# A change to a kernel

A Trainium2 kernel in raw Bass. Each change is traced through the code before it is run; then its result is given, and at the end why.

## The inputs

From the reference program:

~~~python
kernel_name = 'mk_flamingo_gated_d2_seqx_r4_8d3de0'
~~~

The reference program's inputs, by name, type and shape:

~~~text
x: float32 [16, 256, 256]
ctx_1024: float32 [16, 256, 256]
g_xattn: float32 [2]
g_ffn: float32 [2]
L0_xattn_Wq: float32 [256, 256]
L0_xattn_Wk: float32 [256, 256]
L0_xattn_Wv: float32 [256, 256]
L0_ffn_gate_w: float32 [32, 256]
L0_ffn_e_bias: float32 [32]
L0_ffn_up_w: float32 [32, 128, 256]
L0_ffn_down_w: float32 [32, 256, 128]
L0_ffn_shared_up_w: float32 [512, 256]
L0_ffn_shared_down_w: float32 [256, 512]
L1_xattn_wq: float32 [256, 256]
L1_xattn_bq: float32 [256]
L1_xattn_wk: float32 [256, 256]
L1_xattn_bk: float32 [256]
L1_xattn_wv: float32 [256, 256]
L1_xattn_bv: float32 [256]
L1_xattn_wo: float32 [256, 256]
L1_xattn_bo: float32 [256]
L1_ffn_W_fc: float32 [1024, 256]
L1_ffn_W_proj: float32 [256, 1024]
~~~

## The kernel

This version passes the check below. Parts that the changes do not touch are left out, as marked.

~~~python
from contextlib import ExitStack
import numpy as np
import concourse.bass as bass
from concourse import mybir
F32 = mybir.dt.float32
F16 = mybir.dt.float16
I32 = mybir.dt.int32
ALU = mybir.AluOpType
ACT = mybir.ActivationFunctionType
AX_X = mybir.AxisListType.X
P = 128
NB, SEQ, D = 16, 256, 256
DT = D // P
PAIR = 2
T = PAIR * SEQ
TT = T // P
# ... lines 17 to 23 left out
HEADS, HD = 16, 16
# ... lines 25 to 70 left out
class Banks:
    def __init__(self, banks, full, read, steps):
        self.banks, self.full, self.read, self.steps = banks, full, read, list(steps)
    def bank(self, step):
        return self.banks[self.steps.index(step) % len(self.banks)]
    def reader(self, step):
        return self.read[self.steps.index(step) % len(self.banks)]
    def full_at(self, g, step):
        return g * len(self.steps) + self.steps.index(step) + 1
    def read_at(self, g, step, done=1):
        k, n = self.steps.index(step), len(self.banks)
        return HEAD + g * len(range(k % n, len(self.steps), n)) + k // n + done
# ... lines 83 to 107 left out
def by_slot(steps):
    assert len({at for at, _ in steps}) == len(steps)
    return [step for _, step in sorted(steps)]
# ... lines 111 to 158 left out
def build(nc, x, ctx, gates, weights0, weights_r, weights1, consts, ebias, bqk, bv, x_mid, ct_mid, xs, ys, den_mid, out):
    with ExitStack() as whole:
# ... lines 161 to 195 left out
        before = sb("before", [P, GROUPS + 1, EXPERTS], F16, layer0)
# ... lines 197 to 268 left out
        def in_turn(turn, length, steps):
            for at, work, *args in sorted(steps, key=lambda s: s[0]):
# ... lines 271 to 277 left out
        with ExitStack() as first:
# ... lines 279 to 327 left out
            ringf = Banks(psum[2:4], sem("a_front_full"), [sem(f"a_front_read{b}") for b in range(2)],
                          ["k0", "k1", "x0", "x1", "v0", "v1", "q0", "q1"])
# ... lines 330 to 339 left out
            x_high = Signal(sem("a_x_high"), ["x0", "x1"])
# ... lines 341 to 527 left out
            def steps_act(act, g):
                def high_ctx():
                    act.wait_ge(ctx_in, 16 * (g + 1))
                    if g > 0:
                        ringf.wait_full(act, g - 1, "v1")
                        act.wait_ge(ct_out, 16 * g)
                    nc.scalar.activation(ct_hi, ctx_t[:, :, :], ACT.Copy, scale=SX).then_inc(ctx_high.sem, 1)
                def high_x(dt):
                    ringf.wait_full(act, g, f"x{dt}")
                    if g > 0:
                        ringf.wait_full(act, g - 1, "q1")
# ... lines 539 to 547 left out
                def normalise(k):
# ... lines 549 to 551 left out
                    elif g > 0:
                        ringf.wait_full(act, g - 1, "x1")
# ... lines 554 to 1003 left out
                    V.tensor_copy(xt[n % NX][:, 1, :, :].rearrange("p c t -> p (c t)"), turn_bank[1][:, :].bitcast(F16)) \
                     .then_inc(rows_turned[1], 1)
                turned_rows(0)
                for n in range(PAIRS + LAG):
                    if n + 1 < PAIRS:
                        turned_rows(n + 1)
                    if n < PAIRS:
                        dve.wait_ge(relu_done, n + 1)
                        wait(dve, hid_hi_done, n - 1)
                        wait(dve, hid_lo_done, n - 1)
                        V.tensor_tensor(hid[:, n % 2, :], relu[:, n % 2, :], relu[:, n % 2, :], ALU.mult).then_inc(hid_done, 1)
                    if 1 <= n <= PAIRS:
                        m = n - 1
                        dve.wait_ge(hid_hi_done, m + 1)
                        V.tensor_tensor(hid_lo[:, m % NH, :], hid[:, m % 2, :], hid_hi[:, m % NH, :], ALU.subtract) \
                         .then_inc(hid_lo_done, 1)
                    if n >= LAG:
                        tile = 2 * (n - LAG) + 1
                        dve.wait_ge(down_full, tile + 1)
                        wait(dve, stored[tile % NO], 16 * (tile // NO))
                        dve.wait_ge(shared_out, tile // 2 + 1)
                        for h in range(2):
                            ins = V.tensor_scalar(y[:, tile % NO, h, :], y_bank[tile % NY][:, h * D:(h + 1) * D],
                                                  row_share[:, tile // 2 % NS, 1, h:h + 1], None, ALU.mult)
                        ins.then_inc(y_done[1], 1)
                    if 30 <= n < 36:
                        y_rows(n - 30)
                    if n % 8 == 2 and n // 8 < PIECES1:
                        i = n // 8
                        dve.wait_ge(rounded1, i + 1)
                        V.scalar_tensor_tensor(out=w1_lo[:, i * n1:(i + 1) * n1], in0=stage1[i % 2][:, :], scalar=SW,
                                               in1=w1_hi[:, i * n1:(i + 1) * n1], op0=ALU.mult, op1=ALU.subtract) \
                         .then_inc(split1, 1)
            @block.gpsimd
            def _(pool):
                sets = [[pool.alloc_register(f"expert{n}_{i}") for i in range(BATCH_TILES)] for n in range(2)]
                pool.wait_ge(tab_in, 1)
                expert_of = []
                for n in range(PAIRS):
                    if 2 * n % BATCH_TILES == 0:
                        expert_of += entries(pool, 2, 2 * n // BATCH_TILES, sets, EXPERTS - 1)
                    pool.wait_ge(rows_loaded[n % NR], 32 * (n // NR + 1))
                    for j in range(2):
                        wait(pool, y_done[j], n - NS + 1)
                    for j in range(2):
                        ins = nc.gpsimd.tensor_copy(row_share[:, n % NS, j, :].unsqueeze(2),
                                                    rows[n % NR][:, j, :, bass.ds(expert_of[2 * n + j] + D, 1)])
                    ins.then_inc(shared_out, 1)
        layer0.close()
        with ExitStack() as second:
            NXT, NST, NPR, BATCH = 5, 3, 8, 4
            NQ = NB
            x_tok = [sb(f"x1_tok{r}", [P, TT, D], to=second) for r in range(NXT)]
            xn = sb("xn1", [P, TT, D], to=second)
            xn_f = sb("xn1_f", [P, PAIR, D], to=second)
            stats = sb("stats1", [P, TT, 6], to=second)
            moments, moments_f = (sb(f"moments1{n}", [P, TT, 2], to=second) for n in ("", "_f"))
            var_eps, rstd, shift = (sb(f"{n}1", [P, TT], to=second) for n in ("var_eps", "rstd", "shift"))
            var_eps_f, rstd_f, shift_f = (sb(f"{n}1_f", [P, PAIR], to=second) for n in ("var_eps", "rstd", "shift"))
            xt_hi, xt_lo = (sb(f"xt1_{n}", [P, DT, T], F16, second) for n in ("hi", "lo"))
            ct = [sb(f"ct1{p}", [P, 2, DT, T], F16, second) for p in range(2)]
            qk = sb("qk", [P, 2, T], to=second)
            qk_hi, qk_lo = ([sb(f"qk_{n}{p}", [P, 4, T], F16, second) for p in range(2)] for n in ("hi", "lo"))
            v_one = [sb(f"v_one{p}", [P, TT, HEADS, 2 * HD], to=second) for p in range(2)]
            ROLES = 3 * HD
            q_stack, k_stack = ([sb(f"{n}_stack{r}", [P, HEADS // 2, SEQ], F16, second) for r in range(NST)] for n in "qk")
            row_max = [sb(f"row_max{b}", [P, 2, 2, HEADS // 2], to=second) for b in range(PAIR)]
            max_hi, max_lo = (sb(f"max_{n}", [HEADS, SEQ], F16, second) for n in ("hi", "lo"))
            prob = sb("prob", [P, NPR, 2, SEQ], to=second)
            mixed = [sb(f"mixed{b}", [P, 2, 2 * SEQ], to=second) for b in range(PAIR)]
            den = sb("den_rows", [P, 4 * 4 * SEQ // P], to=second)
            den_inv = sb("den_inv", [P, 4 * 4 * SEQ // P], to=second)
            inverse = sb("inverse", [P, 2, 2 * SEQ], to=second)
            att_hi, att_lo = (sb(f"att_{n}", [P, 4, SEQ], F16, second) for n in ("hi", "lo"))
            xf_hi, xf_lo = (sb(f"xf1_{n}", [P, DT, SEQ], F16, second) for n in ("hi", "lo"))
            hid = sb("hid1", [P, 2, 2 * SEQ], to=second)
            hid_hi, hid_lo = (sb(f"hid1_{n}", [P, 2, 2 * SEQ], F16, second) for n in ("hi", "lo"))
            spikes = sb("spikes", [P, 2 * D], to=second)
            LEAST_DRIVE = spike_thresholds()
            heads, pairs = range(HEADS), range(HEADS // 2)
# ... lines 1084 to 1092 stand in the diff
            MIXED = EXP_AT + ROW + 2
            DIVIDE = MIXED + 9
            WO_AT = DIVIDE + 5
            F_AT, UP_AT = WO_AT + 7, WO_AT + 9
            DOWN_LAG = 4
            COUNT_AT = UP_AT + 2 * (UPS - 1) + DOWN_LAG + 1
            FIRED_AT = COUNT_AT + 3
            LAST = FIRED_AT + ROW + 1
            BACK = LAST // TURN
            acc, ubank = psum[0], psum[1]
            firsts = Ring(psum[2:4], sem("c_first_full"), [sem(f"c_first_read{b}") for b in range(2)],
                          [(n, h) for n in range(NQ) for h in heads])
            seconds = Ring(psum[4:6], sem("c_second_full"), [sem(f"c_second_read{b}") for b in range(2)],
                           [(n, h) for n in range(NQ) for h in heads])
            front = Ring(psum[6:7], sem("c_front_full"), [sem("c_front_read")],
                         by_slot([(TURN * g + at, (g, s)) for g in range(GROUPS) for s, at in FRONT.items()]
                                 + [(ROW * n + TURN_AT, (n, "turn")) for n in range(NQ)]))
            tail = Ring(psum[7:8], sem("c_tail_full"), [sem("c_tail_read")],
                        by_slot([(ROW * n + at, (n, s)) for n in range(NQ)
                                 for s, at in [("wo", WO_AT), ("f", F_AT)]
                                 + [(f"up{i}", UP_AT + 2 * i) for i in range(UPS)]]))
            ctx_in = [sem(f"c_ctx_in{p}") for p in range(2)]
            x_in, x_out = ([sem(f"c_x_{n}{r}") for r in range(NXT)] for n in ("in", "out"))
            y_added = [sem(f"c_y_added{tt}") for tt in range(TT)]
            var_done, rsqrt, shifted, normed = (Events(sem(f"c_{n}")) for n in ("var", "rsqrt", "shifted", "normed"))
            var_f, rsqrt_f, shifted_f, normed_f = (Events(sem(f"c_{n}_f")) for n in ("var", "rsqrt", "shifted", "normed"))
            x_high = Events(sem("c_x_high"), DT)
            qk_high, qk_low = (Events(sem(f"c_qk_{n}"), 4) for n in ("high", "low"))
            values = Events(sem("c_values"), TT)
            stacked = [sem(f"c_stacked{r}") for r in range(NST)]
            STACKED = 12 * 16
            max_high, max_done = Events(sem("c_max_high")), Events(sem("c_max_done"))
            max_stacked = sem("c_max_stacked")
            mixing, mix_read = Events(sem("c_mixing"), HEADS // BATCH), Events(sem("c_mix_read"), 2)
            den_in, den_saved, inverse_in = sem("c_den_in"), sem("c_den_saved"), sem("c_inverse_in")
            inverted, att_done, att_high, att_low = (Events(sem(f"c_{n}")) for n in ("inverted", "att", "att_high", "att_low"))
            x_mixed, f_high = Events(sem("c_x_mixed")), Events(sem("c_f_high"))
            hid_done, hid_high, hid_low, down_done = (Events(sem(f"c_{n}"), UPS)
                                                      for n in ("hid", "hid_high", "hid_low", "down"))
            counted, fired = Events(sem("c_counted")), Events(sem("c_fired"))
            preset = sem("c_preset")
            block = second.enter_context(nc.Block())
            def turns(eng, steps_of):
                for t in range(GROUPS + BACK):
                    run(iter(range(TURN)), *[in_turn(back, TURN, steps_of(eng, t - back))
                                             for back in range(BACK, -1, -1) if 0 <= t - back < GROUPS])
            def sequences(g):
                return [(PAIR * g + b, ROW * b) for b in range(PAIR)]
            def x_of(n):
                return x_tok[n // PAIR % NXT][:, 2 * (n % PAIR):2 * (n % PAIR) + 2, :]
            def steps_sp(sp, g):
                def load_ctx(g):
                    if g >= 2:
                        front.wait_full(sp, (g - 2, "v1"))
                    sp.dma_start(ct[g % 2][:, :, :, :].rearrange("p n d t -> p (n d t)"), ct_mid[g]).then_inc(ctx_in[g % 2], 16)
                def load_x(g):
                    wait(sp, x_out[g % NXT], 16 * PAIR * (g // NXT))
                    sp.dma_start(x_tok[g % NXT][:, :, :], x_mid[g]).then_inc(x_in[g % NXT], 16)
                def stack(n, to, first, roles):
                    sp.wait_ge(qk_low.sem, qk_low.at(g, first + 1))
                    if n >= NST:
                        seconds.wait_full(sp, (n - NST, HEADS - 1))
                    else:
                        sp.wait_ge(preset, 1)
                    cols = slice(n % PAIR * SEQ, (n % PAIR + 1) * SEQ)
                    for m in range(2):
                        for r, part in enumerate(roles):
                            sp.dma_start(to[n % NST][64 * m + r * HD:64 * m + (r + 1) * HD, :, :],
                                         part[g % 2][:, first + m, cols]).then_inc(stacked[n % NST], 16)
                def stack_max(n):
                    sp.wait_ge(max_done.sem, max_done.at(n))
                    for m in range(2):
                        for r, part in enumerate((max_hi, max_lo)):
                            at = 64 * m + ROLES + r
                            sp.dma_start(q_stack[n % NST][at:at + 1, :, :], part[8 * m:8 * m + 8, :]).then_inc(max_stacked, 16)
                def load_den(n):
                    sp.wait_ge(mix_read.sem, mix_read.at(n, 1))
                    sp.dma_start(den[:, :], mixed[n % PAIR][HD:HD + 97:32, :, :]).then_inc(den_in, 16)
                def save_den(n):
                    sp.wait_ge(inverted.sem, inverted.at(n))
                    sp.dma_start(den_mid[n % PAIR].rearrange("c (r k) -> (c r) k", k=den.shape[1]), den_inv[:, :]) \
                      .then_inc(den_saved, 16)
                def spread_den(n):
                    sp.wait_ge(den_saved, 16 * (n + 1))
                    for c in range(4):
                        sp.dma_start(inverse[32 * c:32 * c + 32, :, :].rearrange("p n q -> p (n q)"),
                                     den_mid[n % PAIR, c].partition_broadcast(32)).then_inc(inverse_in, 16)
                def store_x(n):
                    sp.wait_ge(fired.sem, fired.at(n))
                    b = n % PAIR
                    sp.dma_start(out[g][:, 2 * b:2 * b + 2, :], x_of(n)).then_inc(x_out[g % NXT], 16)
                steps = []
# ... lines 1185 to 1192 stand in the diff
                return steps
            @block.sync
            def _(sp):
                sp.dma_start(ct[0][:, :, :, :].rearrange("p n d t -> p (n d t)"), ct_mid[0]).then_inc(ctx_in[0], 16)
                sp.dma_start(x_tok[0][:, :, :], x_mid[0]).then_inc(x_in[0], 16)
                turns(sp, steps_sp)
                for r in range(NXT):
                    sp.wait_ge(x_out[r], 16 * PAIR * len(range(r, GROUPS, NXT)))
            def steps_pe(pe, g):
                p = g % 2
                ct_hi, ct_lo = (ct[p][:, n, :, :] for n in range(2))
                def project(s, m, a_hi, a_lo):
                    front.wait_free(pe, (g, f"{s}{m}"))
                    if s == "k":
                        pe.wait_ge(ctx_in[p], 16 * (g // 2 + 1))
                    else:
                        front.wait_read(pe, (g, "x1"))
                    product(pe, front.bank((g, f"{s}{m}"))[:, :],
                            [(weight(w_hi, f"w{s}1", dt * D + m * P, P), weight(w_lo, f"w{s}1", dt * D + m * P, P),
                              a_hi[:, dt, :], a_lo[:, dt, :]) for dt in range(DT)]).then_inc(front.full, 1)
                def turn_x(dt):
                    pe.wait_ge(normed.sem, normed.at(g))
                    front.wait_free(pe, (g, f"x{dt}"))
                    transposes(pe, front.bank((g, f"x{dt}")), xn, dt).then_inc(front.full, 1)
                def values_of(n):
                    front.wait_free(pe, (g, f"v{n}"))
                    for half in range(2):
                        tt = 2 * n + half
                        mm = product(pe, front.bank((g, f"v{n}"))[:, half * D:(half + 1) * D],
                                     [(ct_hi[:, dt, tt * P:(tt + 1) * P], ct_lo[:, dt, tt * P:(tt + 1) * P],
                                       weight(w_hi, "wv1", dt * D, D), weight(w_lo, "wv1", dt * D, D))
                                      for dt in range(DT)])
                    mm.then_inc(front.full, 1)
                def maxima(n, j):
                    if j == 0:
                        pe.wait_ge(stacked[n % NST], STACKED * (n // NST + 1))
                    for m in range(2):
                        firsts.wait_free(pe, (n, 2 * j + m))
                    for qt in range(2):
                        for m in range(2):
                            rows = slice(64 * m, 64 * m + ROLES)
                            mm = pe.matmul(firsts.bank((n, 2 * j + m))[:, qt * SEQ:(qt + 1) * SEQ],
                                           q_stack[n % NST][rows, j, qt * P:(qt + 1) * P], k_stack[n % NST][rows, j, :],
                                           start=True, stop=True, tile_position=(64 * m, 0))
                            if qt == 1:
                                mm.then_inc(firsts.full, 1)
                def turn_max(n):
                    for h in (HEADS - 2, HEADS - 1):
                        firsts.wait_read(pe, (n, h))
                    front.wait_free(pe, (n, "turn"))
                    for qt in range(2):
                        mm = pe.transpose(front.bank((n, "turn"))[0:HEADS, qt * P:(qt + 1) * P],
                                          row_max[n % PAIR][:, qt, :, :].rearrange("p m j -> p (m j)"), ident)
                    mm.then_inc(front.full, 1)
                def scores(n, j):
                    if j == 0:
                        pe.wait_ge(max_stacked, 64 * (n + 1))
                    for m in range(2):
                        seconds.wait_free(pe, (n, 2 * j + m))
                    for kt in range(2):
                        for m in range(2):
                            rows = slice(64 * m, 64 * m + ROLES + 2)
                            mm = pe.matmul(seconds.bank((n, 2 * j + m))[:, kt * SEQ:(kt + 1) * SEQ],
                                           k_stack[n % NST][rows, j, kt * P:(kt + 1) * P], q_stack[n % NST][rows, j, :],
                                           start=True, stop=True, tile_position=(64 * m, 0))
                            if kt == 1:
                                mm.then_inc(seconds.full, 1)
                def mix(n, i):
                    b, half = n % PAIR, i % 2
                    if (n, i) == (0, 0):
                        pe.wait_ge(preset, 2)
                    if i == 0:
                        pe.wait_ge(values.sem, values.at(g, 2 * b + 1))
                    if half == 0:
                        wait(pe, mix_read.sem, mix_read.at(n, i // 2) - 1)
                    for h in range(BATCH * i + BATCH - 2, BATCH * (i + 1)):
                        seconds.wait_read(pe, (n, h))
                    for kt in range(2):
                        for c in range(BATCH):
                            mm = pe.matmul(ubank[32 * c:32 * c + 32, half * SEQ:(half + 1) * SEQ],
# ... lines 1273 to 1314 left out
                steps = ([(FRONT[f"k{m}"], project, "k", m, ct_hi, ct_lo) for m in range(2)]
                         + [(FRONT[f"x{dt}"], turn_x, dt) for dt in range(DT)]
                         + [(FRONT[f"q{m}"], project, "q", m, xt_hi, xt_lo) for m in range(2)]
                         + [(FRONT[f"v{n}"], values_of, n) for n in range(2)])
                for n, late in sequences(g):
                    steps += ([(EXP_AT + 2 * j + late, scores, n, j) for j in pairs]
                              + [(EXP_AT + BATCH * i + 5 + late, mix, n, i) for i in range(HEADS // BATCH)]
                              + [(MAX_AT + 2 * j + late, maxima, n, j) for j in pairs]
                              + [(TURN_AT + late, turn_max, n), (WO_AT + late, project_out, n), (F_AT + late, turn_f, n)]
                              + [(UP_AT + 2 * i + late, up, n, i) for i in range(UPS)]
                              + [(UP_AT + 2 * i + DOWN_LAG + late, down, n, i) for i in range(UPS)])
                return steps
# ... lines 1327 to 1329 left out
            def steps_act(act, g):
                p = g % 2
                def biased(s, m, first, bias):
# ... lines 1333 to 1342 left out
                    nc.scalar.activation(qk_hi[p][:, first + m, :], qk[:, m, :], ACT.Copy).then_inc(qk_high.sem, 1)
                def normalise():
                    act.wait_ge(shifted.sem, shifted.at(g))
                    if g > 0:
                        front.wait_full(act, (g - 1, "x1"))
# ... lines 1348 to 1402 left out
                steps = ([(FRONT[f"k{m}"] + 1, biased, "k", m, 0, 2) for m in range(2)]
                         + [(NORM_X + 5, normalise)]
                         + [(FRONT[f"x{dt}"] + .5, high_x, dt) for dt in range(DT)]
                         + [(FRONT[f"q{m}"] + .5, biased, "q", m, 2, 0) for m in range(2)])
                for n, late in sequences(g):
                    steps += ([(TURN_AT + 1 + late, high_max, n)]
                              + [(EXP_AT + 2 * j + 1 + late, exponents, n, j) for j in pairs]
                              + [(EXP_AT + 8 * (half + 1) + 2 + late, evacuate, n, half) for half in range(2)]
                              + [(DIVIDE + 1 + late, high_att, n), (WO_AT + 5 + late, normalise_f, n), (F_AT + 1 + late, high_f, n)]
                              + [(UP_AT + 2 * i + 1 + late, step, n, i) for i in range(UPS) for step in (rectify, square, high)])
                return steps
# ... lines 1414 to 1417 left out
            def steps_dve(dve, g):
# ... lines 1419 to 1442 left out
                def low_qk(m, first):
                    dve.wait_ge(qk_high.sem, qk_high.at(g, first + m))
                    V.tensor_tensor(qk_lo[p][:, first + m, :], qk[:, m, :], qk_hi[p][:, first + m, :], ALU.subtract) \
# ... lines 1446 to 1479 left out
                    V.tensor_tensor(mixed[n % PAIR][:, :, :], mixed[n % PAIR][:, :, :], inverse[:, :, :], ALU.mult) \
                     .then_inc(att_done.sem, 1)
                def low_att(n):
                    dve.wait_ge(att_high.sem, att_high.at(n))
                    V.tensor_tensor(att_lo[:, :, :].rearrange("p n q -> p (n q)"),
                                    mixed[n % PAIR][:, :, :].rearrange("p n q -> p (n q)"),
                                    att_hi[:, :, :].rearrange("p n q -> p (n q)"), ALU.subtract).then_inc(att_low.sem, 1)
                def add_attention(n):
                    tail.wait_full(dve, (n, "wo"))
                    V.scalar_tensor_tensor(out=x_of(n), in0=tail.bank((n, "wo"))[:, :].rearrange("p (q d) -> p q d", q=2),
                                           scalar=step_of[:, 2:3], in1=x_of(n), op0=ALU.mult, op1=ALU.add) \
                     .then_inc(tail.reader((n, "wo")), 1)
                def moments_of_f(n):
                    tail.wait_read(dve, (n, "wo"))
                    wait(dve, normed_f.sem, normed_f.at(n) - 1)
                    moments_of(x_of(n), PAIR, moments_f, var_eps_f, var_f)
                def shift_of_f(n):
                    dve.wait_ge(rsqrt_f.sem, rsqrt_f.at(n))
                    V.scalar_tensor_tensor(out=shift_f[:, :], in0=moments_f[:, 0:PAIR, 0], scalar=-1.0, in1=rstd_f[:, :],
                                           op0=ALU.mult, op1=ALU.mult).then_inc(shifted_f.sem, 1)
                def low_f(n):
                    dve.wait_ge(f_high.sem, f_high.at(n))
                    V.scalar_tensor_tensor(out=xf_lo[:, :, :].rearrange("p d q -> p (d q)"), in0=tail.bank((n, "f"))[:, :],
                                           scalar=SX, in1=xf_hi[:, :, :].rearrange("p d q -> p (d q)"),
                                           op0=ALU.mult, op1=ALU.subtract).then_inc(tail.reader((n, "f")), 1)
                def low_hid(n, i):
                    dve.wait_ge(hid_high.sem, hid_high.at(n, i))
                    V.tensor_tensor(hid_lo[:, i % 2, :], hid[:, i % 2, :], hid_hi[:, i % 2, :], ALU.subtract) \
                     .then_inc(hid_low.sem, 1)
                def count(n):
                    dve.wait_ge(down_done.sem, down_done.at(n, UPS - 1))
                    V.tensor_scalar(spikes[:, :], acc[:, :], LEAST_DRIVE[0] * (SW * SF), None, ALU.is_ge)
                    for least in LEAST_DRIVE[1:]:
                        dve.drain()
                        ins = V.scalar_tensor_tensor(out=spikes[:, :], in0=acc[:, :], scalar=least * (SW * SF),
                                                     in1=spikes[:, :], op0=ALU.is_ge, op1=ALU.add)
                    ins.then_inc(counted.sem, 1)
                def add_spikes(n):
                    dve.wait_ge(counted.sem, counted.at(n))
                    V.scalar_tensor_tensor(out=x_of(n), in0=spikes[:, :].rearrange("p (q d) -> p q d", q=2),
                                           scalar=step_of[:, 3:4], in1=x_of(n), op0=ALU.mult, op1=ALU.add) \
                     .then_inc(fired.sem, 1)
                steps = ([(NORM_X, moments_x), (NORM_X + 4, shift_x)]
                         + [(FRONT[f"k{m}"] + 2, low_qk, m, 0) for m in range(2)]
                         + [(FRONT[f"x{dt}"] + 1, low_x, dt) for dt in range(DT)]
                         + [(FRONT[f"q{m}"] + 1.5, low_qk, m, 2) for m in range(2)]
                         + [(FRONT[f"v{n}"] + 1, add_bias_v, n) for n in range(2)])
                for n, late in sequences(g):
                    steps += ([(MAX_AT + 2 * j + 1 + late, row_maxima, n, j) for j in pairs]
                              + [(TURN_AT + 2 + late, low_max, n), (MIXED + 3 + late, invert, n), (DIVIDE + late, divide, n),
                                 (DIVIDE + 2 + late, low_att, n), (WO_AT + 1 + late, add_attention, n),
                                 (WO_AT + 1 + late, moments_of_f, n), (WO_AT + 4 + late, shift_of_f, n),
                                 (F_AT + 1.5 + late, low_f, n)]
                              + [(UP_AT + 2 * i + 3 + late, low_hid, n, i) for i in range(UPS)]
                              + [(COUNT_AT + late, count, n), (FIRED_AT + late, add_spikes, n)])
                return steps
            @block.vector
            def _(dve):
                for t in k_stack:
                    ins = V.memset(t[:, :, :], SM)
                ins.then_inc(preset, 1)
                for t in v_one:
                    ins = V.memset(t[:, :, :, HD:], 1.0)
                ins.then_inc(preset, 1)
                turns(dve, steps_dve)
            def add_routed(pool, g, k, tt):
                if k == 0:
                    pool.wait_ge(x_in[g % NXT], 16 * (g // NXT + 1))
                else:
                    pool.wait_ge(y_added[tt], 16 * (TOP_K * g + k))
                nc.gpsimd.indirect_dma_start(x_tok[g % NXT][:, tt, :], None, ys[:, :],
                                             bass.IndirectOffsetOnAxis(y_row[:, g * TT + tt, k:k + 1], axis=0),
                                             compute_op=ALU.add).then_inc(y_added[tt], 16)
            def steps_pool(pool, g):
                def power_x():
                    pool.wait_ge(var_done.sem, var_done.at(g))
                    nc.gpsimd.tensor_tensor(rstd[:, :], var_eps[:, :], minus_half[:, :], ALU.pow).then_inc(rsqrt.sem, 1)
                def power_f(n):
                    pool.wait_ge(var_f.sem, var_f.at(n))
                    nc.gpsimd.tensor_tensor(rstd_f[:, :], var_eps_f[:, :], minus_half[:, 0:PAIR], ALU.pow) \
# ... lines 1560 to 1566 stand in the diff
                return steps
            @block.gpsimd
            def _(pool):
                for s in stored:
                    pool.wait_ge(s, 16 * TILES // len(stored))
                pool.wait_ge(y_row_in, 1)
                for k in range(TOP_K):
                    for tt in range(TT):
                        add_routed(pool, 0, k, tt)
                turns(pool, steps_pool)
def kernel(**inputs):
    import concourse.bacc as _bacc
    from concourse.bass_utils import run_bass_kernel_spmd as _run
    a = {k: np.asarray(v) for k, v in inputs.items()}
    def tokens(v):
        return np.ascontiguousarray(v.reshape(GROUPS, TT, P, D).transpose(0, 2, 1, 3))
    def rows(w, cols=None):
        w = w if cols is None else w[:, cols]
        return w.reshape(DT, P, -1).transpose(1, 0, 2).reshape(P, -1)
    def up(w):
        return w.reshape(-1, P, DT, P).transpose(3, 0, 2, 1).reshape(P, -1)
    def down(w):
        return w.reshape(D, -1, P).transpose(2, 1, 0).reshape(P, -1)
    halves = np.concatenate([np.arange(0, D, 2), np.arange(1, D, 2)])
    by_place = np.arange(D).reshape(HEADS // 2, 2, HD).transpose(1, 2, 0).reshape(D)
    wo = a["L1_xattn_wo"].reshape(4, 4, HD, D).transpose(1, 2, 0, 3)
    wo_rows = np.zeros((4, 2 * HD, 4, D), np.float32)
    wo_rows[:, :HD] = wo
    wo_rows[0, HD, 0] = a["L1_xattn_bo"]
    packed = (
        [rows(a["L0_xattn_Wq"], halves), rows(a["L0_xattn_Wk"], halves), rows(a["L0_xattn_Wv"]),
         rows(a["L0_ffn_gate_w"].T),
         up(a["L0_ffn_shared_up_w"]), down(a["L0_ffn_shared_down_w"])],
        [rows(a["L1_xattn_wq"], by_place), rows(a["L1_xattn_wk"], by_place), rows(a["L1_xattn_wv"]),
         wo_rows.reshape(P, 4 * D), up(a["L1_ffn_W_fc"]), down(a["L1_ffn_W_proj"])],
    )
    for ws, n in zip(packed, WCOLS):
        ws.append(np.zeros((P, n - sum(w.shape[1] for w in ws)), np.float32))
    routed = np.concatenate([up(a["L0_ffn_up_w"].reshape(EXPERTS * P, D)).reshape(P, EXPERTS, DT * P),
                             a["L0_ffn_down_w"].transpose(2, 0, 1)], axis=2)
    routed = routed.reshape(P, EXPERTS // AT_ONCE, AT_ONCE * RCOLS).transpose(1, 0, 2)
    bqk = np.stack([a[n][by_place].reshape(2, P) for n in ("L1_xattn_bq", "L1_xattn_bk")]).reshape(4, P).T
    arrays = {
        "x": tokens(a["x"]), "ctx": a["ctx_1024"].reshape(GROUPS, T, DT, P).transpose(0, 3, 2, 1),
        "gates": np.stack([a["g_xattn"], a["g_ffn"]], axis=1).reshape(4),
        "weights0": np.concatenate(packed[0], axis=1), "weights_r": routed, "weights1": np.concatenate(packed[1], axis=1),
        "consts": constants(),
        "ebias": a["L0_ffn_e_bias"], "bqk": bqk, "bv": a["L1_xattn_bv"],
    }
    arrays = {f"in_{k}": np.ascontiguousarray(v) for k, v in arrays.items()}
    nc = _bacc.Bacc("TRN2", target_bir_lowering=False, num_devices=1)
    aps = [nc.dram_tensor(k, v.shape, F32, kind="ExternalInput").ap() for k, v in arrays.items()]
    x_mid = nc.dram_tensor("x_mid", (GROUPS, P, TT, D), F32, kind="Internal").ap()
    ct_mid = nc.dram_tensor("ct_mid", (GROUPS, P, 2 * DT * T), F16, kind="Internal").ap()
    xs = nc.dram_tensor("xs", (EXPERTS * ROOM, ROW_COLS), F32, kind="Internal").ap()
    ys = nc.dram_tensor("ys", (TILES * TILE, D), F32, kind="Internal").ap()
    out = nc.dram_tensor("out_x", (GROUPS, P, TT, D), F32, kind="ExternalOutput").ap()
    den_mid = nc.dram_tensor("den_mid", (PAIR, 4, 4 * SEQ), F32, kind="Internal").ap()
    build(nc, *aps, x_mid, ct_mid, xs, ys, den_mid, out)
    r = _run(nc, [arrays], core_ids=[0])
    got = r.results[0]["out_x"]
    return got.reshape(GROUPS, P, TT, D).transpose(0, 2, 1, 3).reshape(NB, SEQ, D)
~~~

## The check

Each version is built for the chip and then run in the instruction-level simulator with its race detector on. The run must end, and the outputs must be finite and agree with the reference within bounds. A version can fail by a data race, a semaphore race, a deadlock, NaN or inf, wrong values, a read of memory that it has not written, or a refusal by the build. The simulator fills memory that was never written with NaN and refuses most reads of bytes that still belong to an earlier tile.

## Change 1, to the kernel above

~~~diff
--- before.py
+++ after.py
@@ -1084,9 +1084,10 @@
             UPS = FC // 2
             ROW = 16
             TURN = PAIR * ROW
-            NORM_X = 11
+            NORM_X = 0
             GATHER_AT = NORM_X + 2
-            FRONT = {"k0": 4, "k1": 7, "x0": 19, "x1": 21, "q0": 23, "q1": 25, "v0": 27, "v1": 29}
+            FRONT = {"k0": 4, "k1": 6, "x0": 9, "x1": 11, "q0": 13, "q1": 15, "v0": 27, "v1": 29}
+            STACK_AT = 23
             MAX_AT = TURN
             TURN_AT = MAX_AT + ROW
             EXP_AT = TURN_AT + 7
@@ -1185,8 +1186,8 @@
                 if g + 1 < GROUPS:
                     steps += [(8, load_x, g + 1), (10, load_ctx, g + 1)]
                 for n, late in sequences(g):
-                    steps += [(FRONT["q1"] - 2 + late, stack, n, k_stack, 0, (qk_hi, qk_hi, qk_lo)),
-                              (FRONT["q1"] + 1 + late, stack, n, q_stack, 2, (qk_hi, qk_lo, qk_hi)),
+                    steps += [(STACK_AT + late, stack, n, k_stack, 0, (qk_hi, qk_hi, qk_lo)),
+                              (STACK_AT + 3 + late, stack, n, q_stack, 2, (qk_hi, qk_lo, qk_hi)),
                               (TURN_AT + 3 + late, stack_max, n), (MIXED + .5 + late, load_den, n),
                               (MIXED + 3 + late, save_den, n), (MIXED + 5 + late, spread_den, n),
                               (FIRED_AT + 1 + late, store_x, n)]
@@ -1560,7 +1561,7 @@
                       .then_inc(rsqrt_f.sem, 1)
                 steps = [(NORM_X + 1, power_x)]
                 if g + 1 < GROUPS:
-                    steps += [(GATHER_AT + 3 * k + .75 * tt, add_routed, pool, g + 1, k, tt)
+                    steps += [(GATHER_AT + (TT * k + tt) / 2, add_routed, pool, g + 1, k, tt)
                               for k in range(TOP_K) for tt in range(TT)]
                 for n, late in sequences(g):
                     steps += [(WO_AT + 2 + late, power_f, n)]
~~~

### Trace

1. Hunks.
   - Constants: `NORM_X` 11 → 0, hence `GATHER_AT` 13 → 2. FRONT k1 7 → 6, x0/x1 19/21 → 9/11, q0/q1 23/25 → 13/15; k0 and v stay. New `STACK_AT = 23`. These touch the one-bank `front` ring (psum[6]), `qk`, `qk_hi/lo`, `xn`, `xt_*`, `rstd` and `shift`.
   - SP stacks: `STACK_AT` and `STACK_AT + 3`, still slots 23 and 26.
   - Pool gathers: `GATHER_AT + (TT * k + tt) / 2`, touching `x_tok`, `y_added`, `x_in`.

2. Derived slots: TURN 32, MAX_AT 32, TURN_AT 48, EXP_AT 55, MIXED 73, DIVIDE 82, WO_AT 87, F_AT 94, UP_AT 96. `power_f` is at 89, and 105 for the late sequence: slot 25 two turns on, slot 9 three turns on. `FC` and `TOP_K` are left out.

3. Can two front steps share a slot and trip `by_slot`? The turn entries are at `ROW * n + TURN_AT`, multiples of 16. The others are 32g plus 4, 6, 9, 11, 13, 15, 27, 29, none a multiple of 16. The assertion holds. PE takes its slots from the same names: turn at 0, k0, k1, x0, x1, q0, q1, turn at 16, v0, v1.

4. Does a single bank now close a cycle? Readers in order: k0 ACT 5, k1 ACT 7, x0 ACT 9.5 then DVE 10, x1 11.5 then 12, q0 13.5, q1 15.5, turn 17 and 18, v 28 and 30, turn at slot 0 read at 1 and 2. Every reader precedes the next PE write in slot order. `project` for q waits for x1's read at 12, before 13. No backward edge arises here.

5. The norm chain: moments 0 (DVE), power 1 (Pool), shift 4 (DVE), normalise 5 (ACT), x0 at 9 (PE). Each wait points backward in time. Normalise shares slot 5 with `biased` k0, whose PE step is at 4, so either order on ACT can proceed.

6. Does Pool hang? In turn g it reaches `add_routed(g+1, 0, tt)` at slot 2, where `pool.wait_ge(x_in[...])` needs SP's `load_x` at slot 8 of the same turn. This is a forward wait, new in this version. SP's earlier work in the turn is `stack_max` at 3 (needs `low_max` at 2) and the late k stack at 7. For n = 2g-1 the latter waits for seconds of n-3 = 2g-4, whose last scores are at 69, slot 5 of turn g on PE. Nothing there needs a Pool step after slot 1: the next Pool work besides gathers is `power_f` at 9, feeding `shift_of_f` at 11. The `up` products at 0 to 6 of the turn depend on `power_f` at 25 of the turn before. `load_x` itself waits for stores of group g-4, at slots 15 and 31 of turn g-1. Pool stalls for a time, and no cycle forms. Turn 0 has only `load_x` before the first stacks; the last turns have no gathers.

7. Could gathers of g+1 raise `y_added` while DVE still waits for group g? Pool runs `power_x` at 1 first, which waits `var_done.at(g)`. The body of `moments_x` is left out, but its completion follows its waits. `GATHER_AT = NORM_X + 2` keeps that order. Between passes over one tile, `pool.wait_ge(y_added[tt], 16 * (TOP_K * g + k))` waits for the full count; the Trainium skill's DMA page asks for exactly such a wait before another accumulate to the same bytes.

8. Are `qk_hi/lo[p]` overwritten under a stack DMA? The q writes moved from 23.5 to 13.5 of turn g. The last stack of group g-2 is issued at slot 10 of turn g-1. The late `maxima` of g-2 at slot 16 of turn g-1 waits `STACKED * (n // NST + 1)` on PE, then k0 of g follows at slot 4, and ACT's write needs that bank full. The DMAs have therefore landed; `low_qk` inherits this through `qk_high`.

9. Stacks read what they need? k waits `qk_low.at(g, 1)`, produced at 8; q waits `at(g, 3)`, produced at 16.5, before 26. Event order k0, k1, q0, q1 is unchanged.

10. Single buffers across turns: `xn` is guarded by `front.wait_full(act, (g - 1, "x1"))`. `xt_*` for g follows x0 of g on PE, later than q1 of g-1, and the Trainium skill's tensor engine page says matmuls complete in program order. For `rstd` and `moments`, DVE passed `low_x` of g-1, which follows that group's normalise, before `moments_x(g)`. The WAR on `qk` rests on left-out lines in `biased`; its k-then-q sequence is unchanged.

11. No operand, shape or allocation changes. The riskiest new access is the early gather into `x_tok[(g+1) % 5]`, closed by its `x_in` wait, with step 6 showing that wait to be satisfiable. The forecast is that the check passes, the left-out step bodies leaving a modest doubt.

Verdict before the run: it passes the check (chance of passing: 86 in 100).

### Result

The version passed the check. It also gave the right result on a Trainium2 chip.

## Why change 1 passed

A near version failed with a semaphore race:

~~~text
SemaphoreRace: DVE (I-24488) waits for semaphore $215 c_y_added0 >= 192, which can be met by Pool (I-26115) (incremented it to 112), Pool (I-26131) (incremented it to 128), Pool (I-26147) (incremented it to 144), Pool (I-26163) (incremented it to 160), Pool (I-26179) (incremented it to 176), Pool (I-26195) (incremented it to 192) and also by Pool (I-26115) (incremented it to 112), Pool (I-26131) (incremented it to 128), Pool (I-26147) (incremented it to 144), Pool (I-26163) (incremented it to 160), Pool (I-26179) (incremented it to 176), Pool (I-26195) (incremented it to 192), Pool (I-26211) (incremented it to 208), Pool (I-26227) (incremented it to 224), Pool (I-26243) (incremented it to 24 [cut]
~~~

From that version to this one:

~~~diff
--- before.py
+++ after.py
@@ -1085,6 +1085,8 @@
             ROW = 16
             TURN = PAIR * ROW
-            NORM_X = 11
-            FRONT = {"k0": 4, "k1": 7, "x0": 19, "x1": 21, "q0": 23, "q1": 25, "v0": 27, "v1": 29}
+            NORM_X = 0
+            GATHER_AT = NORM_X + 2
+            FRONT = {"k0": 4, "k1": 6, "x0": 9, "x1": 11, "q0": 13, "q1": 15, "v0": 27, "v1": 29}
+            STACK_AT = 23
             MAX_AT = TURN
             TURN_AT = MAX_AT + ROW
@@ -1185,6 +1187,6 @@
                     steps += [(8, load_x, g + 1), (10, load_ctx, g + 1)]
                 for n, late in sequences(g):
-                    steps += [(FRONT["q1"] - 2 + late, stack, n, k_stack, 0, (qk_hi, qk_hi, qk_lo)),
-                              (FRONT["q1"] + 1 + late, stack, n, q_stack, 2, (qk_hi, qk_lo, qk_hi)),
+                    steps += [(STACK_AT + late, stack, n, k_stack, 0, (qk_hi, qk_hi, qk_lo)),
+                              (STACK_AT + 3 + late, stack, n, q_stack, 2, (qk_hi, qk_lo, qk_hi)),
                               (TURN_AT + 3 + late, stack_max, n), (MIXED + .5 + late, load_den, n),
                               (MIXED + 3 + late, save_den, n), (MIXED + 5 + late, spread_den, n),
@@ -1560,6 +1562,5 @@
                 steps = [(NORM_X + 1, power_x)]
                 if g + 1 < GROUPS:
-                    first = NORM_X + 2 if g == 0 else 0
-                    steps += [(first + (TT * k + tt) / 2, add_routed, pool, g + 1, k, tt)
+                    steps += [(GATHER_AT + (TT * k + tt) / 2, add_routed, pool, g + 1, k, tt)
                               for k in range(TOP_K) for tt in range(TT)]
                 for n, late in sequences(g):
~~~

The fragile place is `y_added[tt]`. It only counts upward, and Pool keeps raising it for group g+1 in the turn where DVE waits for group g. At k = 0 `add_routed` waits only on `x_in`, so nothing inside the gather holds it back for DVE.

What holds it is Pool's program order. `power_x` stands at `NORM_X + 1` and waits `var_done.at(g)`, which DVE raises after that group's moments. `GATHER_AT = NORM_X + 2` puts every gather behind it: slot 2 after slot 1 here, slot 13 after slot 12 in the kernel before the change.

The near version kept `NORM_X = 11` but used `first = NORM_X + 2 if g == 0 else 0`. In turn 1 the gathers for group 2 ran at slots 0 to 11.5, ahead of `power_x` at 12.

The message fits. Six increments of 16 make 96 per group, so the wait for 192 is group 1's, properly met by 112 to 192. It could also be met with 208 and 224, which belong to group 2.

The deciding rule comes from the message: where all increments are equal, as here, those that a wait does not count must be ordered after it or after the increments that it counts. That the wait sits in `moments_x` is likely; that body is left out.

The trace in hindsight. Step 7 decided it: it asked whether group g+1's gathers could raise `y_added` while DVE still waited for group g, and closed this with `power_x` and `GATHER_AT`. Step 11 named a different riskiest access, the `x_tok` gather behind `x_in`.

Step 6 is false in "Turn 0 has only `load_x` before the first stacks": `load_ctx` at slot 10 also precedes the stacks at 23.

Step 6's "`up` products at 0 to 6" and its store slots rest on `UPS`, which depends on a left-out `FC`. Step 7 rests on the unseen `moments_x`, step 10 on unseen parts of `biased` and `low_x`.

The run settles, for the simulator, that Pool's wait for `load_x` makes no cycle; the chip run also ended with the right result.

To carry over. When producer steps for the next group move earlier and raise a counting semaphore shared by all groups, check that the producer first passes a wait showing that the consumer's wait for the current group is over, or that the increments which that wait counts have all been made, in every turn and not only the first.
